# A change to a kernel

A Trainium2 kernel in raw Bass. Each change is traced through the code before it is run; then its result is given, and at the end why.

## The inputs

From the reference program:

~~~python
kernel_name = 'mk_seq_postln_d2_jaxref_r8_804cb2'
~~~

The reference program's inputs, by name, type and shape:

~~~text
L0_attn_x: float32 [2, 1024, 256]
L0_attn_w_qkv: float32 [256, 768]
L0_attn_w_out: float32 [256, 256]
L0_attn_b_out: float32 [256]
L0_ffn_W_up: float32 [1024, 256]
L0_ffn_W_gate: float32 [1024, 256]
L0_ffn_W_down: float32 [256, 1024]
L1_attn_Wq: float32 [256, 256]
L1_attn_Wkv: float32 [256, 128]
L1_attn_Wo: float32 [256, 256]
L1_attn_bo: float32 [256]
L1_ffn_w_gate: float32 [1024, 256]
L1_ffn_w_up: float32 [1024, 256]
L1_ffn_w_down: float32 [256, 1024]
~~~

## The kernel

This version passes the check below. Parts that the changes do not touch are left out, as marked.

~~~python
from contextlib import ExitStack
import numpy as np
import concourse.bass as bass
from concourse import mybir
ALU = mybir.AluOpType
ACT = mybir.ActivationFunctionType
AX = mybir.AxisListType
F32 = mybir.dt.float32
F32R = mybir.dt.float32r
BF16 = mybir.dt.bfloat16
P = 128
B, T, D = 2, 1024, 256
TOK = B * T
NT = TOK // P
TB = T // P
KD = D // P
H, HD = 16, 16
HG = 4
NG = H // HG
N = B * NG
E = 1024
KE = E // P
CH = 512
NC = TOK // CH
RING = 4
CT = CH // P
WIN, GLOB = 32, 64
PARTS = 3
Q_PART = (0, 0, 0, 1, 1, 2)
K_PART = (0, 1, 2, 0, 1, 0)
NPAIR = len(Q_PART)
BUFS = 3
NPOS = 9
# ... lines 34 to 39 left out
class Layer:
    def __init__(self, index):
        self.index = index
        self.first_row = 0 if index == 0 else NPOS
        self.score_rows = self.first_row + NPAIR * HD
        self.rows = self.score_rows + 2
        self.key_sets = HG if index == 0 else 3
        self.kv_width = D if index == 0 else D // HG
# ... lines 48 to 51 left out
def score_steps(qt):
    i0 = qt * P
    turn = max(GLOB, i0 + WIN)
    steps = [("left", a, b, 0) for a, b in cut(GLOB, turn)]
# ... lines 56 to 58 left out
    return sorted(steps, key=lambda s: s[1] // CH)
# ... lines 60 to 70 left out
def plan(layer, late, scores, values, ends):
    units = list(range(HG * TB)) if scores else []
# ... lines 73 to 76 left out
    steps, given = [], 0
# ... lines 78 to 98 left out
    if ends:
        steps += [(what, k, 0) for what, k in tail]
    return steps
def with_preparation(steps, nq):
    at = {2: [("gather", 0), ("turn_attn", 0), ("copy_attn", 0), ("gather", 1)],
          4: [("project", 0), ("add", 0), ("turn_attn", 1), ("copy_attn", 1)],
          6: [("project", 1), ("add", 1), ("normalise", 0)],
          8: [("turn_x", 0), ("high", 0), ("low", 0), ("normalise", 1)],
          10: [("turn_x", 1), ("high", 1), ("low", 1)]}
    out = []
    for step in steps:
        out.append(step)
# ... lines 111 to 117 stand in the diff
    x_loaded = [sem(f"x_loaded{c}") for c in range(NC)] if i == 0 else None
    ident_loaded = sem("ident_loaded") if i == 0 else None
    const_loaded = sem("const_loaded") if i == 0 else None
# ... lines 121 to 124 left out
    xt_dve = sem("xt_dve" + tag)
    proj_full = sem("proj_full" + tag)
    part1 = sem("part1_done" + tag)
# ... lines 128 to 134 stand in the diff
    cw_step = sem("cw_step" + tag)
    xc_ready = sem("xc_ready" + tag)
    ones_set = sem("ones_set" + tag)
    abs_sum = sem("abs_sum" + tag)
    total = sem("abs_total" + tag)
# ... lines 140 to 154 stand in the diff
            xct = sb(st, "xct", [P, KD, TOK], F32)
            xc = sb(st, "xc", [P, CT, D], F32)
            vt = sb(st, "vt", [P, B, T + GLOB], F32)
            cw = sb(st, "cw", [P, 4, NT], F32)
            units = [(b, m, c) for b in range(B) for m in (KD, 0, 1) for c in range(2)]
            v_units = list(range(B))
        turns = [(c, s, k) for c in range(NC) for s in range(1 + i) for k in range(KD)]
        def is_q(m):
            return m < KD
        def rows_of(m):
            return P if i == 0 or is_q(m) else L.kv_width
# ... lines 166 to 171 stand in the diff
            order = [("qk", u) for u in range(len(units))]
            order[4:4] = [("v", 0)]
            order += [("v", 1)]
# ... lines 175 to 186 stand in the diff
                cols = slice(c * CH, (c + 1) * CH)
                if i == 0 or is_q(m):
# ... lines 189 to 201 stand in the diff
                nc.gpsimd.memset(K.ones[:], 1.0).then_inc(ones_set, 1)
                nc.gpsimd.memset(K.power[:], -0.5).then_inc(ones_set, 1)
                pool.wait_ge(x_loaded[NC - 1], 16)
                for j, wt in enumerate(dram.ffn[0]):
                    wt = wt.rearrange("(k p) n -> p k n", p=P)
                    pool.dma_start(wf[:, j, :].rearrange("p (k n) -> p k n", k=wt.shape[1]), wt
                                   ).then_inc(ffn_loaded[j], 16)
                pool.dma_start(K.identb[:], dram.identb).then_inc(const_loaded, 16)
                pool.dma_start(K.tri[:], dram.tri).then_inc(const_loaded, 16)
                pool.dma_start(K.band[:], dram.band).then_inc(const_loaded, 16)
                for j in range(2):
                    pool.dma_start(K.bias[:, j, :], dram.bias[j].to_broadcast((P, D))).then_inc(const_loaded, 16)
                pool.wait_ge(const_loaded, 16 * 5)
        @block.scalar
        def _(act):
            if i == 0:
                act.dma_start(w[:], dram.wq[0].rearrange("(k p) n -> p k n", p=P)).then_inc(w_loaded, 16)
            else:
                act.dma_start(w[:, :, 0:D], dram.wq[1].rearrange("(k p) n -> p k n", p=P)).then_inc(w_loaded, 16)
                act.dma_start(w[:, :, D:NW], dram.wkv.rearrange("(k p) n -> p k n", p=P)).then_inc(w_loaded, 16)
                act.wait_ge(cw_step, 1)
                nc.scalar.activation(cw[:, 1, :], cw[:, 0, :], ACT.Exp, scale=-1.0).then_inc(cw_step, 1)
            for n, (c, s, k) in enumerate(turns):
                if k == 0:
                    act.wait_ge(xt_full, n + 1)
                    dst = xct if s else xt
                    nc.scalar.copy(dst[:, k, c * CH:(c + 1) * CH], ps[:, n % 2, :]).then_inc(xt_act, 1)
# ... lines 229 to 235 stand in the diff
                    if i == 0:
                        b, c = v_units[u]
                        for j in range(2):
                            nc.scalar.copy(K.v_all[:, b * NG:(b + 1) * NG, 2 * c + j, :],
                                           ps[:, 6 + u % 2, j * D:(j + 1) * D].rearrange("p (g d) -> p g d", g=NG)
                                           ).then_inc(v_done, 1)
                    else:
                        nc.scalar.copy(K.v_all[:, u * NG:(u + 1) * NG, :, :],
                                       ps[:, 6 + u, :].rearrange("p (t g d) -> p g t d", t=TB, g=NG)
                                       ).then_inc(v_done, 1)
                    continue
                b, m, c = units[u]
                r = rows_of(m)
# ... lines 249 to 255 stand in the diff
                    if c == 0:
                        nc.scalar.copy(vt[r:P, b, T:T + GLOB], ps[r:P, 2 + u % 4, 0:GLOB]).then_inc(vt_done, 1)
                if u >= 1:
                    second_part(u - 1)
            second_part(len(units) - 1)
        @block.vector
        def _(dve):
# ... lines 263 to 270 left out
            def scaled(c):
                if c >= 1:
                    dve.wait_ge(xt_full, turns.index((c - 1, 1, 1)) + 1)
                for t in range(CT):
                    nc.vector.tensor_scalar(xc[:, t, :], x[:, CT * c + t, :], cw[:, 3, CT * c + t:CT * c + t + 1],
                                            None, ALU.mult).then_inc(xc_ready, 1)
            for n, (c, s, k) in enumerate(turns):
                if i == 1 and s == 0 and k == 0:
                    scaled(c)
                if k == 1:
                    dve.wait_ge(xt_full, n + 1)
                    dst = xct if s else xt
                    nc.vector.tensor_copy(dst[:, k, c * CH:(c + 1) * CH], ps[:, n % 2, :]).then_inc(xt_dve, 1)
# ... lines 284 to 290 stand in the diff
                    j = piece
                    dve.wait_ge(ffn_loaded[j], 16)
                    nc.vector.tensor_reduce(wsum[:, j:j + 1], wf[:, j, :], AX.X, ALU.add,
                                            apply_absolute_value=True).then_inc(abs_sum, 1)
                elif piece == 3:
                    dve.wait_ge(total, 1)
                    nc.vector.tensor_scalar(K.scales[:], ps[:, 0, 0:3], 1.0 / (D * E), QUANT_EPS, ALU.mult,
                                            ALU.add).then_inc(tern, 1)
                    dve.wait_ge(tern, 1)
                    for s in range(2):
                        nc.vector.tensor_scalar(thr[:, s, :], K.scales[:], 0.5 - s, None, ALU.mult).then_inc(tern, 1)
# ... lines 302 to 311 stand in the diff
                        ternary(u - 1)
                    continue
                b, m, c = units[u]
                r = rows_of(m)
                dve.wait_ge(part1, u + 1)
                if u >= RING:
# ... lines 318 to 324 stand in the diff
        @block.tensor
        def _(pe):
# ... lines 327 to 342 left out
            for what, u in order:
                if what == "v":
# ... lines 345 to 358 left out
                    else:
                        pe.wait_ge(vt_done, 3 * (u + 1))
                        for t in range(TB):
                            j0 = GLOB + t * P
                            last = nc.tensor.transpose(ps[:, 6 + u, t * HG * HD:(t + 1) * HG * HD],
                                                       vt[L.kv_width:P, u, j0:j0 + P],
                                                       ident[L.kv_width:P, L.kv_width:P])
                    last.then_inc(v_full, 1)
                    continue
                b, m, c = units[u]
                if u >= 4:
                    pe.wait_ge(rest1, u - 3)
                    copies = sum((2 if cc == 0 else 1) for (_, mm, cc) in units[:u - 3] if mm == KD) if i else 0
                    if copies:
                        pe.wait_ge(vt_done, copies)
                src = xct if i == 1 and is_q(m) else xt
                t0 = b * T + c * CH
                for k in range(KD):
# ... lines 377 to 382 stand in the diff
    ps, attn, ident, identb, tri, band = K.ps, K.attn, K.ident, K.identb, K.tri, K.band
    R0, RS, RA = L.first_row, L.score_rows, L.rows
# ... lines 385 to 397 stand in the diff
    max_done = sem("max_done" + tag)
    m_high = sem("m_high" + tag)
# ... lines 400 to 408 left out
    evicted = sem("evicted" + tag)
    o_turned = sem("o_turned" + tag)
# ... lines 411 to 418 stand in the diff
        prob = sb(st, "prob" + tag, [P, 2, HG, CH], F32)
        wf = K.staging
        negm = sb(st, "negm" + tag, [P, NU], F32)
        mpart = sb(st, "mpart" + tag, [P, 2, P // 2], BF16)
        mrow = sb(st, "mrow" + tag, [P, P], BF16)
        ot = sb(st, "ot" + tag, [P, CH], F32)
        rec = sb(st, "rec" + tag, [P, 2, CT * HG], F32)
        first = plan(L, False, True, False, False)
        start = plan(L, False, True, True, False)
        steady = plan(L, True, True, True, False)
        final = with_preparation(plan(L, True, False, True, True), NQ)
        def all_groups(eng, step):
            step(0, 0, start)
            with eng.Fori(0, (N - 2) // BUFS) as turn_:
                for r in range(BUFS):
                    step(turn_ * BUFS + (r + 1), (r + 1) % BUFS, steady)
            step(N - 1, (N - 1) % BUFS, final)
# ... lines 436 to 451 stand in the diff
                sp.wait_ge(m_copied, n + 1)
                if i == 1 and n + 1 < N:
                    load_turn(n + 1)
# ... lines 455 to 484 stand in the diff
            def stage(n):
                buf = n % BUFS
                if i == 0:
                    nc.gpsimd.tensor_copy(vst[:, buf, :, :, 0:HD],
                                          K.v_all[:, n, :, :].rearrange("p t (h d) -> p t h d", h=HG)
                                          ).then_inc(v_staged, 1)
                else:
                    nc.gpsimd.tensor_copy(vst[:, buf, 0:TB, 0, 0:HD], K.v_all[:, n, :, :]).then_inc(v_staged, 1)
                    nc.gpsimd.tensor_copy(vst[0:GLOB, buf, TB, 0, 0:HD], K.v_all[0:GLOB, n, TB - 1, :]
                                          ).then_inc(v_staged, 1)
            for n in range(BUFS):
# ... lines 496 to 499 left out
            for n in range(N - BUFS):
                if i == 1 and n < 3:
# ... lines 502 to 504 left out
                    pool.dma_start(wf[:].rearrange("p (k n) -> p k n", k=wt.shape[1]), wt).then_inc(w_loaded, 16)
                    pool.wait_ge(w_loaded, 16 * (n + 1))
                    nc.gpsimd.tensor_copy(K.wffn[:, n, 0, :], wf[:]).then_inc(w_cut, 1)
                    pool.wait_ge(w_cut, 2 * n + 1)
                    nc.gpsimd.tensor_tensor(K.wffn[:, n, 1, :], wf[:], K.wffn[:, n, 0, :].bitcast(F32),
                                            ALU.subtract).then_inc(w_cut, 1)
# ... lines 511 to 514 left out
        def score_banks(u):
            return ps[:, S_BANK + 2 * (u % 2):S_BANK + 2 * (u % 2) + 2, :].rearrange("p a c -> p (a c)")
        @block.vector
        def _(dve):
            def step(group, buf, steps):
                for what, k, later in steps:
                    n = group + later
                    if what == "max":
                        lo, hi = maximum_columns(L, k % TB)
                        dve.wait_ge(s_full, n * NU + (k + 1))
                        nc.vector.tensor_reduce(negm[:, k:k + 1], score_banks(k)[:, lo:hi], AX.X, ALU.max,
                                                negate=True).then_inc(max_done, 1)
                    elif what == "rows":
                        dve.wait_ge(max_done, n * NU + NU)
                        nc.vector.tensor_copy(mpart[:, 0, 0:NU], negm[:]).then_inc(m_high, 1)
                        dve.wait_ge(m_high, n + 1)
                        nc.vector.tensor_tensor(mpart[:, 1, 0:NU], negm[:], mpart[:, 0, 0:NU],
                                                ALU.subtract).then_inc(m_cut, 1)
                        dve.wait_ge(m_turned, n + 1)
                        if steps is not first:
                            dve.wait_ge(m_sent, n * 32)
                        nc.vector.tensor_copy(mrow[:], ps[:, SIDE, :].bitcast(BF16)[:, 0:P]).then_inc(m_copied, 1)
                    elif what == "norm":
# ... lines 538 to 540 left out
                        side = ps[:, SIDE, :].rearrange("p (a d) -> p a d", d=2 * HD)
                        nc.vector.reciprocal(rec[:, k, :], side[:, :, HD]).then_inc(o_rec, 1)
# ... lines 543 to 554 left out
        def _(act):
            def step(group, buf, steps):
                for what, k, later in steps:
                    n = group + later
                    if what == "exp":
                        half, kt = quads[k // HG]
                        lo, hi = columns_of(L, half, kt)
                        rows = key_tile(L, kt)[1]
                        q = k // HG
                        if k % HG == 0 and (q >= 2 or steps is not start):
                            act.wait_ge(values_done, n * NQ + (q - 1))
                        act.wait_ge(t_full, n * NX + (k + 1))
                        nc.scalar.activation(prob[0:rows, q % 2, k % HG, lo % CH:lo % CH + hi - lo],
                                             ps[0:rows, T_BANK + k % 2, lo % CH:lo % CH + hi - lo],
                                             ACT.Exp).then_inc(exp_done, 1)
                    elif what == "evict":
                        act.wait_ge(values_done, n * NQ + (last_quad[k] + 1))
                        if k == 1:
                            act.wait_ge(o_turned, n * 2 + 1)
# ... lines 574 to 580 stand in the diff
            def score(u, par):
                h, qt = u // TB, u % TB
                i0 = qt * P
                S = score_banks(u)
                q = qop[0:RS, par, h, i0:i0 + P]
                def mm(a, b, lhs, rhs, start):
                    return nc.tensor.matmul(S[:, a:b], lhs, rhs, start=start, stop=True, skip_group_check=True)
                if i == 0:
                    for a, b in cut(0, i0 + P):
                        mm(a, b, q, kop[0:RS, par, h, a:b], True)
# ... lines 591 to 602 left out
            def shifted(k, par):
# ... lines 604 to 606 left out
                j0, rows = key_tile(L, kt)
# ... lines 608 to 625 left out
            def values(qd, par):
# ... lines 627 to 631 left out
                if uniform:
                    for t in range(TB):
                        for h in range(HG):
                            nc.tensor.matmul(ps[32 * h:32 * h + 32, O_BANK, 0:GLOB], vst[:, par, t, 0, :],
                                             K.ones[:, 0:GLOB], start=(t == 0), stop=True, skip_group_check=True)
                for h in range(HG):
                    last = nc.tensor.matmul(ps[32 * h:32 * h + 32, O_BANK, lo % CH:lo % CH + hi - lo],
                                            vst[:, par, vt_, h % v_heads, :],
                                            prob[:, qd % 2, h, lo % CH:lo % CH + hi - lo],
                                            start=opening and not uniform, stop=True, skip_group_check=True)
                return last
            def step(group, buf, steps):
                for what, k, later in steps:
                    n = group + later
# ... lines 646 to 652 stand in the diff
                            pe.wait_ge(max_done, n * NU + (k - 1))
# ... lines 654 to 659 stand in the diff
                                            mpart[:].rearrange("p k u -> p (k u)"), identb[:]).then_inc(m_turned, 1)
                    elif what == "exp":
# ... lines 662 to 664 left out
                        if k >= 2 or steps is not start:
                            pe.wait_ge(exp_done, n * NX + (k - 1))
                        shifted(k, b).then_inc(t_full, 1)
                    elif what == "values":
# ... lines 669 to 673 left out
                        pe.wait_ge(exp_done, n * NX + HG * (k + 1))
                        values(k, b).then_inc(values_done, 1)
                    elif what == "norm":
                        pe.wait_ge(evicted, n * 2 + (k + 1))
                        if k == 1 and not (steps is final and later == 0):
                            pe.wait_ge(m_copied, n + 2)
                        elif k == 1 or steps is not start:
# ... lines 681 to 683 left out
                        for j in range(CT):
                            last = nc.tensor.transpose(ps[:, SIDE, j * P:(j + 1) * P], ot[:, j * P:(j + 1) * P],
                                                       ident[:])
# ... lines 687 to 694 stand in the diff
            for b in range(BUFS):
                used[b] = 1
            step(-1, -1, first)
            step(0, 0, start)
            with pe.Fori(0, (N - 2) // BUFS) as turn_:
                for r in range(BUFS):
                    used[(r + 2) % BUFS] = turn_ + (1 + (r + 2) // BUFS)
                    step(turn_ * BUFS + (r + 1), (r + 1) % BUFS, steady)
            step(N - 1, (N - 1) % BUFS, final)
class Preparation:
    STEPS = ("gather", "turn_attn", "copy_attn", "project", "add", "inverse", "normalise", "turn_x", "high", "low")
    def __init__(self, nc, sem, sb, stack, K, L):
        tag = str(L.index)
        self.nc, self.K = nc, K
        self.wo_loaded = sem("wo_loaded" + tag)
        self.residual = sem("residual" + tag)
        self.normed = sem("normed" + tag)
        self.gathered = sem("gathered" + tag)
        self.a_full = sem("a_full" + tag)
        self.a_done = sem("a_done" + tag)
        self.y_full = sem("y_full" + tag)
        self.n_full = sem("n_full" + tag)
        self.n_hi = sem("n_hi" + tag)
        self.n_lo = sem("n_lo" + tag)
        self.gate_full = sem("gate_full" + tag)
        self.added = [sem(f"added{tag}{s}") for s in range(2)]
        self.stat = [sem(f"stat{tag}{s}") for s in range(2)]
        self.mean_done = [sem(f"mean_done{tag}{s}") for s in range(2)]
        self.eps_done = [sem(f"eps_done{tag}{s}") for s in range(2)]
        self.rstd = [sem(f"rstd{tag}{s}") for s in range(2)]
        self.normal = [sem(f"normal{tag}{s}") for s in range(2)]
        self.stats = sb(stack, "stats" + tag, [P, 2, NT, 6], F32)
        self.mv = sb(stack, "mv" + tag, [P, 2, NT, 2], F32)
        self.inv = sb(stack, "inv" + tag, [P, 2, 2, NT], F32)
        self.wo = sb(stack, "wo" + tag, [P, KD, D], F32)
        self.ag = K.staging[:, 0:CT * D].rearrange("p (t d) -> p t d", t=CT)
        self.at = K.staging[:, CT * D:].rearrange("p (k c) -> p k c", k=KD)
        self.xs = sb(stack, "xs" + tag, [P, 2, 2, KD, CH], F32R)
    def bank(self, c, k):
        return self.K.ps[:, (0, 2, 6, 6)[c] + k, :]
    def dve(self, dve, what, c):
        nc, K = self.nc, self.K
        if what == "gather":
# ... lines 738 to 740 left out
            if c >= 1:
                dve.wait_ge(self.a_full, KD * c)
# ... lines 743 to 745 left out
        elif what == "copy_attn":
            if c >= 1:
                dve.wait_ge(self.y_full, 2 * c)
            for k in range(KD):
                dve.wait_ge(self.a_full, KD * c + k + 1)
                nc.vector.tensor_copy(self.at[:, k, :], self.bank(c, k)).then_inc(self.a_done, 1)
        elif what == "add":
            dve.wait_ge(self.residual, NT)
            for half in range(2):
                t0 = CT * c + 2 * half
# ... lines 756 to 762 stand in the diff
            for k in range(KD):
# ... lines 764 to 770 stand in the diff
            nc.vector.bn_stats(self.stats[:, second, t, :], x[:, t, :]).then_inc(self.stat[second], 1)
        for t in range(CT * c, CT * c + CT):
            dve.wait_ge(self.stat[second], t + 1)
            nc.vector.bn_aggr(self.mv[:, second, t, :], self.stats[:, second, t, :]).then_inc(self.mean_done[second], 1)
    def normalise(self, dve, c, second):
        nc, x = self.nc, self.K.x
        dve.wait_ge(self.rstd[second], c + 1)
        for t in range(CT * c, CT * c + CT):
            nc.vector.tensor_scalar(x[:, t, :], x[:, t, :], self.mv[:, second, t, 0:1],
                                    self.inv[:, second, 1, t:t + 1], ALU.subtract, ALU.mult
                                    ).then_inc(self.normal[second], 1)
    def inverse(self, pool, c, second):
        nc = self.nc
        tiles = slice(CT * c, CT * c + CT)
        pool.wait_ge(self.mean_done[second], CT * (c + 1))
        nc.gpsimd.tensor_scalar(self.inv[:, second, 0, tiles], self.mv[:, second, tiles, 1], LN_EPS, 0.0, ALU.add,
                                ALU.add).then_inc(self.eps_done[second], 1)
        pool.wait_ge(self.eps_done[second], c + 1)
        nc.gpsimd.tensor_tensor(self.inv[:, second, 1, tiles], self.inv[:, second, 0, tiles], self.K.power[:],
                                ALU.pow).then_inc(self.rstd[second], 1)
    def act(self, act, what, c):
        nc = self.nc
        if what == "high":
            if c >= 2:
                act.wait_ge(self.gate_full, KE * (c - 1))
            for k in range(KD):
                act.wait_ge(self.n_full, c * KD + k + 1)
                nc.scalar.copy(self.xs[:, c % 2, 0, k, :], self.bank(c, k)).then_inc(self.n_hi, 1)
    def pe(self, pe, what, c):
        nc, K = self.nc, self.K
        if what == "turn_attn":
            pe.wait_ge(self.gathered, c + 1)
            if c == 3:
                pe.wait_ge(self.n_lo, KD * c)
# ... lines 805 to 809 left out
        elif what == "project":
            if c == 0:
                pe.wait_ge(self.wo_loaded, 16)
            pe.wait_ge(self.a_done, KD * (c + 1))
# ... lines 814 to 827 left out
def feed_forward(nc, sem, sb, K, L, dram, prep):
    i = L.index
    tag = str(i)
    ps, x = K.ps, K.x
# ... lines 832 to 845 left out
    with ExitStack() as st:
# ... lines 847 to 855 left out
        if last_layer:
            @block.sync
            def _(sp):
                for c in range(NC):
                    sp.wait_ge(prep.normal[1], CT * (c + 1))
                    sp.dma_start(out_dst[:, CT * c:CT * c + CT, :], x[:, CT * c:CT * c + CT, :]).then_inc(stored, 16)
                sp.wait_ge(stored, 16 * NC)
        @block.gpsimd
        def _(pool):
            for u in range(NC * KE):
                c, e = u // KE, u % KE
                pool.wait_ge(h_hi, u + 1)
                nc.gpsimd.tensor_tensor(hs[:, e, 1, :], hf[:, u % 2, :], hs[:, e, 0, :].bitcast(F32),
                                        ALU.subtract).then_inc(h_lo, 1)
# ... lines 870 to 876 left out
        def _(act):
            def round_hidden(u):
# ... lines 879 to 882 left out
                nc.scalar.copy(hs[:, e, 0, :], hf[:, u % 2, :]).then_inc(h_hi, 1)
            for u in range(NC * KE):
# ... lines 885 to 891 left out
                for what, k in between.get(u, ()):
                    prep.act(act, what, k)
            round_hidden(NC * KE - 1)
        @block.vector
        def _(dve):
            def add_second(c):
                for half in range(2):
                    t0 = CT * c + 2 * half
                    dst = x[:, t0:t0 + 2, :].rearrange("p t d -> p (t d)")
                    dve.wait_ge(down_full, 2 * c + half + 1)
# ... lines 902 to 908 stand in the diff
                dve.wait_ge(silu_done, u + 1)
                if u >= 2:
                    dve.wait_ge(h_lo, u - 1)
                nc.vector.scalar_tensor_tensor(out=hf[:, u % 2, :], in0=ps[:, 2 * (u % 2) + 1, :],
                                               scalar=K.scales[:, 1:2] if i == 0 else 1.0, in1=sg[:, u % 2, :],
                                               op0=ALU.mult, op1=ALU.mult).then_inc(hid, 1)
                for what, k in between.get(u, ()):
                    prep.dve(dve, what, k)
# ... lines 917 to 923 left out
        def _(pe):
            def unit(u):
                c, e = u // KE, u % KE
                if e == 0 and c >= 2:
                    pe.wait_ge(prep.n_lo, KD * (c + 1))
# ... lines 929 to 942 left out
            def down(c):
                pe.wait_ge(h_lo, KE * (c + 1))
                for half in range(2):
                    if c >= 1:
                        pe.wait_ge(prep.added[1], 2 * (c - 1) + half + 1)
# ... lines 948 to 964 left out
def build(nc, dram):
    layers = (Layer(0), Layer(1))
    dram.q_parts = [nc.dram_tensor(f"q_parts{i}", (PARTS, N, HD, HG * T), BF16, kind="Internal").ap()
                    for i in range(2)]
    dram.k_parts = [nc.dram_tensor(f"k_parts{i}", (PARTS, N, HD, layers[i].key_sets * T), BF16, kind="Internal").ap()
                    for i in range(2)]
    with ExitStack() as top:
        def sb(stack, name, shape, dt):
            return stack.enter_context(nc.sbuf_tensor(name, shape, dt))
        def sem(name):
            return top.enter_context(nc.semaphore(name))
        K = Chip()
        K.ps = top.enter_context(nc.psum_tensor("ps", [P, 8, CH], F32))
        K.x = sb(top, "x", [P, NT, D], F32)
        K.ident = sb(top, "ident", [P, P], F32)
        K.identb = sb(top, "identb", [P, P], BF16)
        K.tri = sb(top, "tri", [P, 2, P], BF16)
        K.band = sb(top, "band", [P, P + 2 * WIN], BF16)
        K.ones = sb(top, "ones", [P, P], F32)
        K.power = sb(top, "power", [P, CT], F32)
        K.scales = sb(top, "scales", [P, 3], F32)
        K.bias = sb(top, "bias", [P, 2, D], F32)
        for L in layers:
            with ExitStack() as layer:
                K.wffn = sb(layer, f"ffn_parts{L.index}", [P, 3, 1 + L.index, KD * E], F32R)
                K.attn = sb(layer, f"attn{L.index}", [P, N, TB, HG * HD], F32)
                K.staging = sb(layer, f"staging{L.index}", [P, KD * E], F32)
# ... lines 992 to 998 stand in the diff
    u = np.ascontiguousarray(a, np.float32).view(np.uint32)
    return ((u + 0x7FFF + ((u >> 16) & 1)) >> 16).astype(np.uint16)
def three_parts(a):
    parts = []
    for _ in range(PARTS):
# ... lines 1004 to 1007 left out
def constants():
    r = np.arange(P)
    tri = np.where(r[None, :] > r[:, None], -1e30, 0.0)
    c = np.arange(P + 2 * WIN)
    band = np.where(np.abs(c[None, :] - WIN - r[:, None]) <= WIN, -1e9, 0.0)
    pos = np.arange(T)
    high, low, unit = (pos // P * P).astype(np.float32), (pos % P).astype(np.float32), np.ones(T, np.float32)
    left = np.stack([high] * 3 + [low] * 3 + [unit] * 3)
    mixed = np.where(((pos - GLOB) // GLOB) % 2 == 0, 1.0, -1.0).astype(np.float32)
    kpos = np.stack([left, -left, left * mixed], axis=1)
    slopes = np.float32(2.0 ** (-(2.0 ** -(np.log2(H) - 3.0)))) ** np.arange(1, H + 1, dtype=np.float32)
    s = three_parts(slopes)
    g = three_parts(-(slopes[:, None] * pos[None, :].astype(np.float32)))
    qpos = np.stack([np.broadcast_to(a[:, None], (H, T)) for a in (*s, *s)] + g).astype(np.float32)
    late = (pos % P >= P // 2).astype(np.float32)
    def by_group(a):
        a = a.reshape(NPOS, NG, HG, T).transpose(1, 0, 2, 3)
        return np.concatenate([a] * B)
    return {
        "ident": np.eye(P, dtype=np.float32), "identb": bf16_bits(np.eye(P)),
        "tri": bf16_bits(np.stack([tri, tri.T], axis=1)), "band": bf16_bits(band), "kpos": bf16_bits(kpos),
        "qpos": bf16_bits(by_group(qpos)), "qturn": bf16_bits(by_group(2.0 * qpos * late)),
    }
def kernel(**inputs):
# ... lines 1032 to 1053 left out
    dram = Dram()
    dram.x, dram.out = t["x"], out
    dram.ident, dram.identb, dram.tri, dram.band = t["ident"], t["identb"], t["tri"], t["band"]
    dram.kpos, dram.qpos, dram.qturn = t["kpos"], t["qpos"], t["qturn"]
    dram.wq, dram.wkv = (t["w_qkv0"], t["w_q1"]), t["w_kv1"]
    dram.wo, dram.bias = (t["w_out0"], t["w_out1"]), (t["b_out0"], t["b_out1"])
    dram.ffn = ((t["up0"], t["gate0"], t["down0"]), (t["gate1"], t["up1"], t["down1"]))
# ... lines 1061 to 1063 left out
~~~

## The check

Each version is built for the chip and then run in the instruction-level simulator with its race detector on. The run must end, and the outputs must be finite and agree with the reference within bounds. A version can fail by a data race, a semaphore race, a deadlock, NaN or inf, wrong values, a read of memory that it has not written, or a refusal by the build. The simulator fills memory that was never written with NaN and refuses most reads of bytes that still belong to an earlier tile.

## Change 1, to the kernel above

~~~diff
--- before.py
+++ after.py
@@ -111,7 +111,7 @@
         if step[0] == "values" and step[2] == 0:
             out += [(what, c, 0) for what, c in at.get(step[1], ())]
     return out
-def project(nc, sem, sb, K, L, dram):
+def project(nc, sem, sb, K, L, dram, prep):
     i = L.index
     tag = str(i)
     ps, x, ident = K.ps, K.x, K.ident
@@ -128,7 +128,8 @@
     rest1 = sem("rest1_done" + tag)
     part2 = sem("part2_done" + tag)
     part3 = sem("part3_done" + tag)
-    sent = [sem(f"parts_sent{tag}{k}") for k in range(RING)]
+    operands = K.operands
+    sent = operands.sent
     v_full = sem("v_full" + tag)
     v_done = sem("v_done" + tag)
     vt_done = sem("vt_done" + tag)
@@ -140,15 +141,16 @@
     tern = sem("ternary_step" + tag)
     NW = 3 * D if i == 0 else D + 2 * L.kv_width
     with ExitStack() as st:
-        xt = sb(st, "xt" + tag, [P, KD, TOK], F32)
+        xt = K.attn[:].rearrange("p n t d -> p (n t d)").rearrange("p (k t) -> p k t", k=KD)
         w = sb(st, "wqkv" + tag, [P, KD, NW], F32)
-        part = sb(st, "part" + tag, [P, RING, PARTS, CH], BF16)
-        rest = sb(st, "rest" + tag, [P, RING, CH], F32)
+        part = [buf[:, BUFS - 1, :, :].rearrange("p h t -> p (h t)")[:, j * PARTS * CH:(j + 1) * PARTS * CH]
+                .rearrange("p (k c) -> p k c", k=PARTS) for buf in (K.qop, K.kop) for j in range(RING // 2)]
+        rest = K.staging[:].rearrange("p (r c) -> p r c", r=RING)
         if i == 0:
             wf = sb(st, "wffn", [P, 3, KD * E], F32)
             wsum = sb(st, "wsum", [P, 3], F32)
             thr = sb(st, "thr", [P, 2, 3], F32)
-            below = K.staging
+            below = prep.xs[:].rearrange("p r s k c -> p (r s k c)")[:, 0:KD * E]
             units = [(b, m, c) for b in range(B) for m in range(2 * KD) for c in range(2)]
             v_units = [(b, c) for b in range(B) for c in range(TB // 2)]
         else:
@@ -166,6 +168,8 @@
         def sent_before(u, k):
             return sum(1 if i == 0 or is_q(m) else L.key_sets
                        for w_, (_, m, _) in enumerate(units[:u]) if w_ % RING == k)
+        K.parts_in_dram = [16 * sent_before(len(units), k) for k in range(RING)]
+        half_way = len(units) // 2
         if i == 0:
             order = [o for u in range(0, len(units), 2) for o in (("qk", u), ("qk", u + 1), ("v", u // 2))]
         else:
@@ -175,12 +179,21 @@
         block = st.enter_context(nc.Block())
         @block.sync
         def _(sp):
-            if i == 0:
+            if i == 1:
+                operands.constants(sp, 0)
+                operands.constants(sp, 1)
+            else:
                 xv = dram.x.rearrange("(t p) d -> p t d", p=P)
                 sp.dma_start(ident[:], dram.ident).then_inc(ident_loaded, 16)
                 for c in range(NC):
                     sp.dma_start(x[:, CT * c:CT * c + CT, :], xv[:, CT * c:CT * c + CT, :]).then_inc(x_loaded[c], 16)
+                operands.constants(sp, 0)
+                operands.constants(sp, 1)
             for u, (b, m, c) in enumerate(units):
+                if u == half_way + 2:
+                    for k in range(RING):
+                        sp.wait_ge(sent[k], 16 * sent_before(half_way, k))
+                    operands.load(sp, 0)
                 sp.wait_ge(part3, u + 1)
                 sp.wait_ge(part2, u + 1)
                 r = rows_of(m)
@@ -189,13 +202,12 @@
                     g0 = b * NG + (m % KD) * (NG // KD)
                     dst = (dram.q_parts if is_q(m) else dram.k_parts)[i][:, g0:g0 + NG // KD]
                     dst = dst.rearrange("k g d (h t) -> (g d h) k t", t=T)[:, :, cols]
-                    sp.dma_start(dst, part[0:r, u % RING, :, :]).then_inc(sent[u % RING], 16)
+                    sp.dma_start(dst, part[u % RING][0:r, :, :]).then_inc(sent[u % RING], 16)
                 else:
                     dst = dram.k_parts[i][:, b * NG:(b + 1) * NG].rearrange("k g d (s t) -> s (g d) k t", t=T)
                     for s in range(L.key_sets):
-                        sp.dma_start(dst[s, :, :, cols], part[0:r, u % RING, :, :]).then_inc(sent[u % RING], 16)
-            for k in range(RING):
-                sp.wait_ge(sent[k], 16 * sent_before(len(units), k))
+                        sp.dma_start(dst[s, :, :, cols], part[u % RING][0:r, :, :]).then_inc(sent[u % RING], 16)
+            operands.load(sp, 1)
         if i == 0:
             @block.gpsimd
             def _(pool):
@@ -229,7 +241,7 @@
             def second_part(u):
                 r = rows_of(units[u][1])
                 act.wait_ge(rest1, u + 1)
-                nc.scalar.copy(part[0:r, u % RING, 1, :], rest[0:r, u % RING, :]).then_inc(part2, 1)
+                nc.scalar.copy(part[u % RING][0:r, 1, :], rest[0:r, u % RING, :]).then_inc(part2, 1)
             for what, u in order:
                 if what == "v":
                     act.wait_ge(v_full, u + 1)
@@ -249,7 +261,7 @@
                 act.wait_ge(proj_full, u + 1)
                 if u >= RING:
                     act.wait_ge(sent[u % RING], 16 * sent_before(u, u % RING))
-                nc.scalar.activation(part[0:r, u % RING, 0, :], ps[0:r, 2 + u % 4, :], ACT.Copy,
+                nc.scalar.activation(part[u % RING][0:r, 0, :], ps[0:r, 2 + u % 4, :], ACT.Copy,
                                      scale=0.25 if is_q(m) else 1.0).then_inc(part1, 1)
                 if i == 1 and not is_q(m):
                     nc.scalar.copy(vt[r:P, b, c * CH:(c + 1) * CH], ps[r:P, 2 + u % 4, :]).then_inc(vt_done, 1)
@@ -284,7 +296,7 @@
             def third_part(u):
                 r = rows_of(units[u][1])
                 dve.wait_ge(part2, u + 1)
-                nc.vector.tensor_tensor(part[0:r, u % RING, 2, :], rest[0:r, u % RING, :], part[0:r, u % RING, 1, :],
+                nc.vector.tensor_tensor(part[u % RING][0:r, 2, :], rest[0:r, u % RING, :], part[u % RING][0:r, 1, :],
                                         ALU.subtract).then_inc(part3, 1)
             def ternary(piece):
                 if piece < 3:
@@ -302,10 +314,10 @@
                 else:
                     j = piece - 4
                     dve.wait_ge(tern, 3 + 2 * j)
-                    nc.vector.tensor_scalar(below[:], wf[:, j, :], thr[:, 1, j:j + 1], None, ALU.is_lt).then_inc(tern, 1)
+                    nc.vector.tensor_scalar(below, wf[:, j, :], thr[:, 1, j:j + 1], None, ALU.is_lt).then_inc(tern, 1)
                     dve.wait_ge(tern, 4 + 2 * j)
                     nc.vector.scalar_tensor_tensor(out=K.wffn[:, j, 0, :], in0=wf[:, j, :], scalar=thr[:, 0, j:j + 1],
-                                                   in1=below[:], op0=ALU.is_gt, op1=ALU.subtract).then_inc(tern, 1)
+                                                   in1=below.bitcast(F32), op0=ALU.is_gt, op1=ALU.subtract).then_inc(tern, 1)
             for what, u in order:
                 if what == "v":
                     if i == 0 and u >= 1:
@@ -318,7 +330,7 @@
                     dve.wait_ge(part3, u - RING + 1)
                 nc.vector.scalar_tensor_tensor(
                     out=rest[0:r, u % RING, :], in0=ps[0:r, 2 + u % 4, :], scalar=0.25 if is_q(m) else 1.0,
-                    in1=part[0:r, u % RING, 0, :], op0=ALU.mult, op1=ALU.subtract).then_inc(rest1, 1)
+                    in1=part[u % RING][0:r, 0, :], op0=ALU.mult, op1=ALU.subtract).then_inc(rest1, 1)
                 if u >= 1:
                     third_part(u - 1)
             third_part(len(units) - 1)
@@ -377,6 +389,31 @@
                     last = nc.tensor.matmul(ps[:, 2 + u % 4, :], w[:, k, m * P:(m + 1) * P],
                                             src[:, k, t0:t0 + CH], start=(k == 0), stop=(k == KD - 1))
                 last.then_inc(proj_full, 1)
+class Operands:
+    def __init__(self, nc, sem, K, L, dram):
+        tag = str(L.index)
+        self.K, self.L, self.dram = K, L, dram
+        self.loaded = [sem(f"operands_loaded{tag}{k}") for k in range(BUFS)]
+        self.const_rows = [sem(f"constant_rows{tag}{k}") for k in range(2)]
+        self.sent = [sem(f"parts_sent{tag}{k}") for k in range(RING)]
+        self.loads = 2 * NPAIR + L.index
+        self.consts = 1 + L.index
+    def constants(self, sp, buf):
+        L, kop, kpos = self.L, self.K.kop, self.dram.kpos
+        sp.dma_start(kop[L.score_rows:L.rows, buf, :, :],
+                     kpos[NPOS - 2:NPOS, 0:1, :].to_broadcast((2, L.key_sets, T))).then_inc(self.const_rows[buf // (BUFS - 1)], 16)
+        if L.index == 1:
+            sp.dma_start(kop[0:NPOS, buf, :, :], kpos).then_inc(self.const_rows[buf // (BUFS - 1)], 16)
+    def load(self, sp, n):
+        L, qop, kop, buf = self.L, self.K.qop, self.K.kop, n % BUFS
+        for r in range(NPAIR):
+            rows = slice(L.first_row + HD * r, L.first_row + HD * (r + 1))
+            sp.dma_start(qop[rows, buf, :, :].rearrange("p h t -> p (h t)"),
+                         self.dram.q_parts[L.index][Q_PART[r], n]).then_inc(self.loaded[buf], 16)
+            sp.dma_start(kop[rows, buf, :, :].rearrange("p h t -> p (h t)"),
+                         self.dram.k_parts[L.index][K_PART[r], n]).then_inc(self.loaded[buf], 16)
+        if L.index == 1:
+            sp.dma_start(qop[0:NPOS, buf, :, :], self.dram.qpos[n]).then_inc(self.loaded[buf], 16)
 def attend(nc, sem, sb, K, L, dram, prep):
     i = L.index
     tag = str(i)
@@ -385,13 +422,12 @@
     quads = quads_of(L)
     NU, NX, NQ = HG * TB, HG * len(quads), len(quads)
     last_quad = [max(q for q in range(NQ) if quads[q][0] == half) for half in range(2)]
-    group_loads = 2 * NPAIR + i
+    operands, qop, kop = K.operands, K.qop, K.kop
+    loaded = operands.loaded
     S_BANK, T_BANK, O_BANK, SIDE = 0, 4, 6, 7
-    loaded = [sem(f"operands_loaded{tag}{k}") for k in range(BUFS)]
     turn_loaded = sem("turning_operand_loaded") if i == 1 else None
     fills = sem("constants_filled" + tag)
     FILLS = 2 + 2 * i
-    const_rows = sem("constant_rows" + tag)
     v_staged = sem("v_staged" + tag)
     residual = prep.residual
     s_full = sem("s_full" + tag)
@@ -411,8 +447,6 @@
     o_rec = sem("o_rec" + tag)
     normed = prep.normed
     with ExitStack() as st:
-        qop = sb(st, "qop" + tag, [P, BUFS, HG, T], BF16)
-        kop = sb(st, "kop" + tag, [P, BUFS, L.key_sets, T], BF16)
         turn = sb(st, "qturn", [P, HG, T], BF16) if i == 1 else None
         v_heads = HG if i == 0 else 1
         vst = sb(st, "vst" + tag, [P, BUFS, TB + i, v_heads, 2 * HD], F32)
@@ -436,16 +470,6 @@
         block = st.enter_context(nc.Block())
         @block.sync
         def _(sp):
-            def load(n):
-                buf = n % BUFS
-                for r in range(NPAIR):
-                    rows = slice(R0 + HD * r, R0 + HD * (r + 1))
-                    sp.dma_start(qop[rows, buf, :, :].rearrange("p h t -> p (h t)"),
-                                 dram.q_parts[i][Q_PART[r], n]).then_inc(loaded[buf], 16)
-                    sp.dma_start(kop[rows, buf, :, :].rearrange("p h t -> p (h t)"),
-                                 dram.k_parts[i][K_PART[r], n]).then_inc(loaded[buf], 16)
-                if i == 1:
-                    sp.dma_start(qop[0:NPOS, buf, :, :], dram.qpos[n]).then_inc(loaded[buf], 16)
             def load_turn(n):
                 sp.dma_start(turn[0:NPOS, :, :], dram.qturn[n]).then_inc(turn_loaded, 16)
             def send_rows(n):
@@ -455,30 +479,28 @@
                 for k in range(2):
                     sp.dma_start(qop[RS + k:RS + k + 1, n % BUFS, :, :].rearrange("o h t -> o (h t)"),
                                  mrow[k * P // 2:k * P // 2 + NU, :]).then_inc(m_sent, 16)
-            for buf in range(BUFS):
-                for v in range(L.key_sets):
-                    sp.dma_start(kop[RS:RA, buf, v, :], dram.kpos[NPOS - 2:NPOS, 0, :]).then_inc(const_rows, 16)
-                    if i == 1:
-                        sp.dma_start(kop[0:NPOS, buf, v, :], dram.kpos[:, v, :]).then_inc(const_rows, 16)
-            sp.wait_ge(fills, FILLS)
-            load(0)
             if i == 1:
+                sp.wait_ge(fills, 1)
                 load_turn(0)
+            for k in range(RING):
+                sp.wait_ge(operands.sent[k], K.parts_in_dram[k])
+            operands.constants(sp, BUFS - 1)
+            operands.load(sp, BUFS - 1)
             sp.dma_start(prep.wo[:], dram.wo[i].rearrange("(k p) n -> p k n", p=P)).then_inc(prep.wo_loaded, 16)
-            load(1)
             send_rows(0)
-            load(2)
             for n in range(N - 1):
                 if 1 <= n <= N - BUFS:
                     sp.wait_ge(values_done, n * NQ)
-                    load(n - 1 + BUFS)
+                    operands.load(sp, n - 1 + BUFS)
                 send_rows(n + 1)
         @block.gpsimd
         def _(pool):
-            nc.gpsimd.memset(vst[:], 1.0).then_inc(fills, 1)
-            nc.gpsimd.memset(mpart[:], 0.0).then_inc(fills, 1)
             if i == 1:
                 nc.gpsimd.memset(turn[:], 0.0).then_inc(fills, 1)
+                pool.wait_ge(fills, 1)
+            nc.gpsimd.memset(mpart[:], 0.0).then_inc(fills, 1)
+            nc.gpsimd.memset(vst[:], 1.0).then_inc(fills, 1)
+            if i == 1:
                 pool.wait_ge(fills, 3)
                 nc.gpsimd.memset(vst[GLOB:P, :, TB, :, :], 0.0).then_inc(fills, 1)
             pool.wait_ge(fills, FILLS)
@@ -574,7 +596,6 @@
                         nc.scalar.copy(ot[:], ps[:, O_BANK, :]).then_inc(evicted, 1)
                     elif what in Preparation.STEPS:
                         prep.act(act, what, k)
-            act.wait_ge(fills, FILLS)
             all_groups(act, step)
         @block.tensor
         def _(pe):
@@ -646,7 +667,11 @@
                     b = (buf + later) % BUFS
                     if what == "max":
                         if k == 0:
-                            pe.wait_ge(loaded[b], times_used(n, b) * (16 * group_loads))
+                            if steps is first:
+                                pe.wait_ge(operands.const_rows[0], 16 * operands.consts * (BUFS - 1))
+                            elif steps is steady:
+                                pe.wait_ge(operands.const_rows[1], 16 * operands.consts)
+                            pe.wait_ge(loaded[b], times_used(n, b) * (16 * operands.loads))
                             if i == 1:
                                 pe.wait_ge(turn_loaded, n * 16 + 16)
                         if steps is not first or k >= 2:
@@ -654,6 +679,8 @@
                         score(k, b).then_inc(s_full, 1)
                     elif what == "rows":
                         pe.wait_ge(m_cut, n + 1)
+                        if steps is first:
+                            pe.wait_ge(fills, FILLS)
                         if steps is not first:
                             pe.wait_ge(normed, n * 2 - 1)
                         nc.tensor.transpose(ps[:, SIDE, :].bitcast(BF16)[:, 0:P],
@@ -687,8 +714,6 @@
                         last.then_inc(o_turned, 1)
                     elif what in Preparation.STEPS:
                         prep.pe(pe, what, k)
-            pe.wait_ge(fills, FILLS)
-            pe.wait_ge(const_rows, 16 * BUFS * L.key_sets * (1 + i))
             used = [0] * BUFS
             def times_used(n, b):
                 return used[b]
@@ -756,7 +781,7 @@
                 dst = K.x[:, t0:t0 + 2, :].rearrange("p t d -> p (t d)")
                 dve.wait_ge(self.y_full, 2 * c + half + 1)
                 nc.vector.tensor_tensor(dst, self.bank(c, half), dst, ALU.add).then_inc(self.added[0], 1)
-            self.measure(dve, c, 0)
+            self.mean_and_variance(dve, c, 0)
         elif what == "normalise":
             self.normalise(dve, c, 0)
         elif what == "low":
@@ -764,7 +789,7 @@
                 dve.wait_ge(self.n_hi, c * KD + k + 1)
                 nc.vector.tensor_tensor(self.xs[:, c % 2, 1, k, :], self.bank(c, k),
                                         self.xs[:, c % 2, 0, k, :].bitcast(F32), ALU.subtract).then_inc(self.n_lo, 1)
-    def measure(self, dve, c, second):
+    def mean_and_variance(self, dve, c, second):
         nc, x = self.nc, self.K.x
         for t in range(CT * c, CT * c + CT):
             dve.wait_ge(self.added[second], t // 2 + 1)
@@ -902,7 +927,7 @@
                     nc.vector.scalar_tensor_tensor(out=dst, in0=ps[:, 4 + half, :],
                                                    scalar=K.scales[:, 2:3] if i == 0 else 1.0, in1=dst,
                                                    op0=ALU.mult, op1=ALU.add).then_inc(prep.added[1], 1)
-                prep.measure(dve, c, 1)
+                prep.mean_and_variance(dve, c, 1)
             for u in range(NC * KE):
                 c, e = u // KE, u % KE
                 dve.wait_ge(gate_full, u + 1)
@@ -992,7 +1017,10 @@
                 prep = Preparation(nc, sem, sb, layer, K, L)
                 with ExitStack() as values:
                     K.v_all = sb(values, f"v_all{L.index}", [P, N, TB, L.kv_width // NG], F32)
-                    project(nc, sem, sb, K, L, dram)
+                    K.qop = sb(values, f"qop{L.index}", [P, BUFS, HG, T], BF16)
+                    K.kop = sb(values, f"kop{L.index}", [P, BUFS, L.key_sets, T], BF16)
+                    K.operands = Operands(nc, sem, K, L, dram)
+                    project(nc, sem, sb, K, L, dram, prep)
                     attend(nc, sem, sb, K, L, dram, prep)
                 feed_forward(nc, sem, sb, K, L, dram, prep)
 def bf16_bits(a):
~~~

### Trace

1. The hunks in order.
- `project` gains `prep`. `sent` now comes from `K.operands`.
- `xt` becomes a view of `K.attn`. `part` becomes four views into slot 2 of `K.qop` and `K.kop`. `rest` becomes a view of `K.staging`, and `below` a view of `prep.xs`.
- `K.parts_in_dram` and `half_way` are new.
- The SP stream of `project` gains `constants` for slots 0 and 1, `load(0)` at `half_way + 2` and `load(1)` at the end. It loses its final `sent` waits.
- Indexing of `part` changes on ACT, DVE and SP. `below` is read through `bitcast(F32)`.
- `Operands` is new, with `loaded`, `const_rows[2]` and `sent`.
- `attend` loses its own `qop`, `kop`, `load` and constant rows. SP waits `operands.sent`, then fills slot 2.
- Pool memsets are reordered. ACT and PE lose their opening `fills` waits; PE gains `const_rows` waits and a `fills` wait in "rows".
- `measure` is renamed. `build` allocates `qop` and `kop` beside `v_all`.

2. View sizes. `K.attn` holds 8·8·64 = 4096 fp32, and `xt` needs 2·2048 = 4096. `K.staging` holds 2048, and `rest` needs 4·512 = 2048. A `qop` slot is 4096 bf16 and two parts need 2·3·512 = 3072. A `kop` slot is 4096 in layer 0 and 3·1024 = 3072 in layer 1, an exact fit. `prep.xs` holds 4096 and `below` takes 2048. All fit.

3. Does the longer life of `qop` and `kop` exhaust SBUF? Bytes per partition: the top tensors are about 20636. Layer 0 adds 24576 + 16384 + 8192 + 19712, giving 89500. Adding `v_all` 16384 and the operands 49152 gives 155036. Projection adds 12288 + 24576 + 36, about 191936. Layer 1 reaches 20636 + 49152 + 16384 + 8192 + 19712 + 4096 + 24576 + 18432 = 161180. Its projection adds 3072 + 16384 + 4096 + 8704 + 256, about 193692; its attention adds about 30784, giving 191964. The Trainium skill's SBUF page leaves about 208 KiB, or 212992 bytes. There is room.

4. Do the views collide inside `project`? `part` lies only in slot 2 (`BUFS - 1`), while `constants` and `load` there address slots 0 and 1. `rest` owns staging because `below` has moved away; `prep.ag`, `prep.at` and the `wf` of `attend` use staging only in a later block. `xt` is read by PE in `project`, and `attn` is an output of attention. `xs` is next written by "high" on ACT. The blocks separate these engine accesses. DMAs still outstanding at the boundary need their own check, in step 7.

5. Is `below` legal? It is an F32R SBUF output of `tensor_scalar`, holding 0 or 1, values that rounding leaves alone. `K.wffn` is also an F32R output. The reader takes the F32 bits after `dve.wait_ge(tern, 4 + 2 * j)`, so the read follows the write's completion. The next piece's write waits `3 + 2 * j`, which for j=1 is 5 and includes the previous read's increment. This closes.

6. Can the half-way wait pass early through later DMAs on the same semaphore? The skill's DMA page warns of exactly this when two in-flight DMAs share a semaphore.
Layer 0: 16 units, `half_way` 8, wait at u=10. Every `sent_before(8, k)` is 2, so the wait is for 32. Units 8 and 9 may be in flight on `sent[0]` and `sent[1]`. SP issued unit 8 only after `part3` and `part2` reached 9. Those follow `part1` 9, whose activation came after `act.wait_ge(sent[0], 32)`. Unit 8's increments therefore cannot supply any of the first 32. Unit 9 has the same chain. `sent[2]` and `sent[3]` carry only units 2, 6 and 3, 7.
Layer 1: 12 units, `half_way` 6, wait at u=8. The counts are k=0: 3+1 = 4, k=1: 4, k=2: 1, k=3: 1, so 64, 64, 16, 16. Units 6 and 7 are in flight on `sent[2]` and `sent[3]`, and ACT waited for 16 on each before writing their parts. Closed by that ACT wait.
Does group 0 need only that half? `b` is the outermost loop in both unit lists, so the first half writes groups 0 to 3 of queries and keys. Later stores touch groups 4 to 7. `load(1)` reads group 1, also covered, and SP has already passed the wait. Those waits concern DMAs already issued, so SP does not block itself.

7. The removed final waits. At the end of `project` stores may still read slot 2, and DRAM groups 4 to 7 may be incomplete. In `attend`, SP waits `operands.sent[k]` for `K.parts_in_dram[k]`: 64 each in layer 0; in layer 1 units 0, 4, 8 give 3+1+1, so 80; units 1, 5, 9 give 80; units 2, 6, 10 give 1+3+1, 80; units 3, 7, 11 give 80. These are the totals, so no other increment remains. Only then come `constants(sp, 2)` and `load(2)`. Later loads follow in SP order. `send_rows(0)` and `send_rows(1)` touch slots 0 and 1 and also follow. Slot 2 is protected.

8. Constant rows. `buf // (BUFS - 1)` maps slots 0 and 1 to semaphore 0 and slot 2 to semaphore 1. The DMA count per slot is 1 + index. In `first`, PE waits 16·consts·2, the full total: 32 or 64. This covers group 0 and also group 1, whose scores run in `start`. `steady` waits 16·consts for slot 2, first used for group 2. No wait rests on a partial count. The broadcast source is `[2, key_sets, T]`, matching the destination; layer 1's `kpos` is `[9, 3, 1024]`, matching `kop[0:9, buf]`. The destination steps partitions only in dim 0. Rows 0:96 plus 96:98, and 0:9, 9:105, 105:107, cover all operand rows; the last two of `qop` come from `send_rows`.

9. Load counts. `loads` is 12 or 13. Slot 0 gets groups 0, 3, 6. `used` begins at 1, and the loop sets slot 2 to `turn_ + 1` and slots 0 and 1 to `turn_ + 2`. Scores of groups 2, 3, 4 wait for 1, 2, 2 loads, then 2, 3, 3 for groups 5, 6, 7. `load(3)` waits `values_done` of NQ, after PE consumed `load(0)`, so the shared semaphore has no mixture.

10. Moved fills. Layer 1: turn gives 1, Pool waits for it, `mpart` and `vst` give 3, Pool waits, the tail memset gives 4 = FILLS. SP's `wait_ge(fills, 1)` can be met only by the turn memset, and PE reads `turn` behind `turn_loaded`. In layer 0 FILLS is 2. Pool still waits FILLS before staging values.
ACT's printed work touches `prob`, `ot`, `xs` and PSUM, none of the memset tensors, so its dropped wait guards nothing visible. PE reads all of `mpart` only after `m_cut` and the new `fills` wait.

11. Can DVE write `mpart[:, 0, 0:NU]` before the Pool memset? Formerly PE's opening wait also ordered this through `s_full`. Now DVE needs a `fills` wait of its own or another chain from the memset. The lines before DVE's group calls are left out, and the diff removes no DVE wait. The printed lines neither show the wait nor show it absent. This stays a modest residual risk. `mpart` is now memset ahead of `vst`, so the memset would also finish early, though that is timing and not order.

12. Names. Both visible callers use `mean_and_variance`. `K.qop`, `K.kop` and `K.operands` exist before `project`, as do `K.attn`, `K.staging` and `prep`. `BUFS` and `NPAIR` are globals. One semaphore more per layer is small.

13. Weighing. No certain fault follows from the printed lines. The riskiest new access is `load(0)` from DRAM while projection still stores; the ACT wait on `sent` before reusing a part closes it. Reuse of slot 2 closes with the full `parts_in_dram` waits. The unseen DVE wait on `fills` is the main doubt, and would show as a data race. The forecast is a pass.

Verdict before the run: it passes the check (chance of passing: 83 in 100).

### Result

The version failed with a data race.

~~~text
RaceCondition: Single-core race (core 0)
WRITE(mpart0) without proper synchronization with prior op WRITE(mpart0) which is Pool instruction #15, but this WRITE is only synchronized with Pool instructions through #14.
Prior Instruction I-630 :  PL Memset out=[dt.bfloat16@mpart0_set:[[128, 128], [1, 128]]] mode=Const constant=0  update:S[constants_filled0]++1
Current Instruction I-738 : DVE TensorCopy wait:S[max_done0]>=32 out=[dt.bfloat16@mpart0_set:[[128, 128], [1, 32]]] in=[dt.float32@negm0_set:[[32, 128], [1, 32]]]  update:S[m_high0]++1
~~~

## Trying a fix

Step 11 names this fault: DVE's `tensor_copy` into `mpart0`, I-738, waits only `max_done0` >= 32, leaving it ordered through Pool #14, not memset #15. Removing PE's opening `fills` wait exposed it. The repair needs DVE's own `fills` wait before its first `mpart` write.

~~~diff
--- before.py
+++ after.py
@@ -549,4 +549,6 @@
                     elif what == "rows":
                         dve.wait_ge(max_done, n * NU + NU)
+                        if steps is first:
+                            dve.wait_ge(fills, FILLS)
                         nc.vector.tensor_copy(mpart[:, 0, 0:NU], negm[:]).then_inc(m_high, 1)
                         dve.wait_ge(m_high, n + 1)
~~~

`FILLS` is the complete count, 2 in layer 0 and 4 in layer 1, so the wait covers the `mpart` memset. Pool reaches that count without waiting for DVE, so no cycle forms. The later write to the second half and all later groups follow in DVE order. The main risk is a second fault that this race hid, in the early loads or the reuse of slot 2; the printed waits appear to close both. Chance of passing: 86 in 100.

The patched version passed the check.

The pass confirms that the race is gone and that the build and outputs hold; the patched version was not run on a chip. The patch cures the fault: the new wait stands before DVE's first write to `mpart`. It gives up only the freedom of that write to run ahead of the Pool fills. PE's `fills` wait in "rows" is now redundant, because `m_cut` carries the order. DVE's call of `step` with `first` stands in the left-out lines; that the wait comes in time there rests on the pass.

Two sentences of the try are too narrow. Removing PE's opening wait did not expose the race alone: the change also took `load(0)` out from behind SP's `sp.wait_ge(fills, FILLS)`. DVE's own wait is one repair and not the only one, since a `fills` wait of PE before its first score would restore the order too.

## Why change 1 failed

The deciding rule is that two engines' writes to the same bytes need a semaphore chain; the Trainium skill's overview calls unsynced concurrent access a real hazard. Before the change, one chain ran memset, `fills`, PE score, `s_full`, DVE reduction. A second ran from `fills` through SP's wait, `load(0)` and `loaded` to the same PE score. The change removed both. PE's replacement wait follows `m_cut`, which DVE raises after both its writes, so it orders the read but neither write. A late memset on a chip would zero the maxima, and nothing forbids one (not run).

The trace in hindsight. Step 11 found the right pair and the lost path, then called it "a modest residual risk", leaving open a DVE wait in the left-out lines before the group calls. The run shows that no such wait ordered the copy. A removed wait whose transitive job nothing printed takes over should have led the forecast.

Step 10 noted that PE reads `mpart` after the new `fills` wait. That protects the read from an unfinished memset, not the data from being overwritten. Step 1's list leaves out that SP's `sp.wait_ge(fills, FILLS)` ahead of `load(0)` is gone, so step 11 weighed only one of the two lost paths.

Step 3 has two wrong sums. Layer 0's `w` takes 2 · 768 · 4 = 6144 bytes, not 12288, so that total is 185792. Layer 1's attention adds 30848, not 30784, giving 192028. Both still fit.

To carry over. When an engine's wait is removed or moved later, list every other engine and DMA that was ordered through what that engine did next. Check that each of their accesses to the bytes behind the wait, writes as well as reads, still follows by some chain.
